# A change to a kernel

A Trainium2 kernel in raw Bass. Each change is traced through the code before it is run; then its result is given, and at the end why.

## The inputs

From the reference program:

~~~python
kernel_name = 'mk_xattn_ffn_d1_seqx_r8_18c863'
~~~

The reference program's inputs, by name, type and shape:

~~~text
x: float32 [8, 128, 512]
ctx_4096: float32 [8, 128, 512]
mask_1x1xSxS2_bk0: bool [1, 1, 128, 128]
L0_xattn_Wq: float32 [512, 4096]
L0_xattn_Wk: float32 [512, 1024]
L0_xattn_Wv: float32 [512, 1024]
L0_xattn_Wo: float32 [4096, 512]
L0_ffn_w1: float32 [1376, 512]
L0_ffn_w2: float32 [1376, 512]
L0_ffn_w3: float32 [512, 1376]
~~~

## The kernel

This version passes the check below. Parts that the changes do not touch are left out, as marked.

~~~python
import numpy as np
import concourse.bass as bass
import concourse.mybir as mybir
B, S, D = 8, 128, 512
TOK = B * S
KT = D // 128
NKV, G, DH = 8, 4, 128
NQ = NKV * G
HID = 1376
HT = -(-HID // 128)
HLAST = HID - 128 * (HT - 1)
BLK = 64
NFW = 11 * D
CH = 22 * BLK
MULT, CAP = 0.08838834764831845, 30.0
EPS = 1e-5
NF4_CODE = [-1.0, -0.6961928009986877, -0.5250730514526367, -0.39491748809814453, -0.28444138169288635,
            -0.18477343022823334, -0.09105003625154495, 0.0, 0.07958029955625534, 0.16093020141124725,
            0.24611230194568634, 0.33791524171829224, 0.44070982933044434, 0.5626170039176941,
            0.7229568362236023, 1.0]
def nf4_constants():
    code = np.array(NF4_CODE, np.float32)
    bounds = (code[:-1] + code[1:]) * np.float32(0.5)
    steps = []
    for i in range(15):
        d = np.float32(code[i + 1] - code[i])
        for c in (d, np.nextafter(d, np.float32(9)), np.nextafter(d, np.float32(-9))):
            if np.float32(code[i] + c) == code[i + 1]:
                steps.append(float(c))
                break
    assert len(steps) == 15
    return [float(b) for b in bounds], steps
def build(nc, x_d, ctx_t, wk_d, wv_d, wq_d, wo_d, nf_first, nf_rest, mask_t, table_d, out_d):
    from contextlib import ExitStack
    f32, f32r, u8 = mybir.dt.float32, mybir.dt.float32r, mybir.dt.uint8
    ALU, ACT, AX = mybir.AluOpType, mybir.ActivationFunctionType, mybir.AxisListType
    BOUNDS, STEPS = nf4_constants()
    ctx = ExitStack()
    with ctx:
        def sem(name):
            return ctx.enter_context(nc.semaphore(name))
        def sb(name, shape, dt=f32, where=ctx):
            return where.enter_context(nc.sbuf_tensor(name, shape, dt))
# ... lines 44 to 75 left out
        with ExitStack() as ffn:
# ... lines 77 to 81 left out
            hf = sb("hf", [128, 2, 512], f32, ffn)
            wgh = sb("wgh", [128, 2, 2, KT, 128], f32r, ffn)
            wgl = sb("wgl", [128, 2, 2, KT, 128], f32r, ffn)
        kcur = sb("kcur", [128, 2, 512])
        vcur = sb("vcur", [128, B, DH + 1])
        sw = sb("sw", [128, 2, 512])
        eb = sb("eb", [128, 2, 512])
        qT = sb("qT", [128, 2, G, 512])
        wqh = sb("wqh", [128, G, KT, 128], f32r)
        wql = sb("wql", [128, G, KT, 128], f32r)
        with ExitStack() as kv_phase:
            wch0 = sb("wch0", [128, KT, 512], f32r, kv_phase)
            wcl0 = sb("wcl0", [128, KT, 512], f32r, kv_phase)
            wch1 = sb("wch1", [128, KT, 512], f32r, kv_phase)
            wcl1 = sb("wcl1", [128, KT, 512], f32r, kv_phase)
        wch, wcl = [wch0, wch1], [wcl0, wcl1]
        woh0 = sb("woh0", [128, G, D], f32r)
        wol0 = sb("wol0", [128, G, D], f32r)
        ath = sb("ath", [128, 4, 512], f32r)
        atl = sb("atl", [128, 4, 512], f32r)
        vst = sb("vst", [128, 4, 512])
        with ExitStack() as context:
            cth = sb("cth", [128, KT, TOK], f32r, context)
            ctl = sb("ctl", [128, KT, TOK], f32r, context)
        sb("ffn_place", [128, 6144])
        woh1 = sb("woh1", [128, G, D], f32r)
        wol1 = sb("wol1", [128, G, D], f32r)
        woh, wol = [woh0, woh1], [wol0, wol1]
        ks_d = nc.dram_tensor("ks_scratch", (NKV, 2, 128, 512), f32, kind="Internal").ap()
        vs_d = nc.dram_tensor("vs_scratch", (NKV, 2, 128, B // 2, DH), f32, kind="Internal").ap()
        dq12 = nc.dram_tensor("dq12_scratch", (128, 2 * NFW), f32, kind="Internal").ap()
        dq3 = nc.dram_tensor("dq3_scratch", (128, NFW), f32, kind="Internal").ap()
        bank = [ctx.enter_context(nc.psum_tensor(f"bank{i}", [128, 512], f32)) for i in range(5)]
        avp = ctx.enter_context(nc.psum_tensor("avp", [128, 2, 512], f32))
        trp = ctx.enter_context(nc.psum_tensor("trp", [128, 512], f32))
        prj, prj2, lgp = [bank[0], bank[1]], [bank[2], bank[3]], bank[4]
        trg = [trp, lgp]
        tab_in, mask_in, x_in = sem("tab_in"), sem("mask_in"), sem("x_in")
        piece_in = [sem(f"piece_in{i}") for i in range(4)]
        early_in = [sem(f"early_in{i}") for i in range(8)]
        piece_hi, piece_lo, piece_lo_dve = sem("piece_hi"), sem("piece_lo"), sem("piece_lo_dve")
        k_out = [sem(f"k_out{i}") for i in range(8)]
        v_out = [sem(f"v_out{i}") for i in range(4)]
        k_in = [sem("k_in0"), sem("k_in1")]
        v_in = [sem("v_in0"), sem("v_in1")]
        nf_in, nf_step, nf_above, nf_out = sem("nf_in"), sem("nf_step"), sem("nf_above"), sem("nf_out")
        consts, masks, mask_count = sem("consts"), sem("masks"), sem("mask_count")
        ln_var, ln_guess, ln_step = sem("ln_var"), sem("ln_guess"), sem("ln_step")
        xn_done, xt_done, xt_hi, xt_lo = sem("xn_done"), sem("xt_done"), sem("xt_hi"), sem("xt_lo")
        proj_done, swapped, cos_done, sin_done, roped = (sem("proj_done"), sem("swapped"), sem("cos_done"),
                                                         sem("sin_done"), sem("roped"))
        vproj_done, v_copied = sem("vproj_done"), sem("v_copied")
        logits_done, tanh_done, exp_done, weights_done = (sem("logits_done"), sem("tanh_done"), sem("exp_done"),
                                                          sem("weights_done"))
        av_done, recip_done, an_done = sem("av_done"), sem("recip_done"), sem("an_done")
        at_done, at_hi, at_lo = sem("at_done"), sem("at_hi"), sem("at_lo")
        out_done, y_done = sem("out_done"), sem("y_done")
        wt_done, wt_hi, wt_lo = sem("wt_done"), sem("wt_hi"), sem("wt_lo")
        gate_done, silu_done, h_done, h_hi, h_lo = (sem("gate_done"), sem("silu_done"), sem("h_done"), sem("h_hi"),
                                                    sem("h_lo"))
        mask_step = sem("mask_step")
        down_done, final_done, stored = sem("down_done"), sem("final_done"), sem("stored")
        block = ctx.enter_context(nc.Block())
        def wait(eng, what, value):
            if not isinstance(value, int) or value > 0:
                eng.wait_ge(what, value)
        NSTEP = NKV * B
        NUNIT = NKV * 2 * G
        AHEAD = 6
        def unit_parts(u):
            return u // 8, u % 8 // 4, u % 4
        NK = 16
        WQ0, WO0 = 24, 28
        NF_STEPS = 20
        def split(eng, n):
            if isinstance(n, int) and n <= WO0:
                wait(eng, piece_lo, (n + 1) // 2)
                wait(eng, piece_lo_dve, n // 2)
            else:
                eng.wait_ge(piece_lo, n - WO0 // 2)
        def source(n):
            if 4 <= n < 12:
                return early[:, n - 4, :], early_in[n - 4], 16
            return stage[:, n % 4, :], piece_in[n % 4], 16 * (1 if n < 4 else n // 4 - 1)
        def parts(n):
            k, c = n % 4, n // 4
            if c in (0, 2):
                return cth[:, k, c * 256:c * 256 + 512], ctl[:, k, c * 256:c * 256 + 512]
            if c < 6:
                i = {1: 0, 3: 1, 4: 0, 5: 1}[c]
                return wch[i][:, k, :], wcl[i][:, k, :]
            return wqh[:, k, :, :].rearrange("p k n -> p (k n)"), wql[:, k, :, :].rearrange("p k n -> p (k n)")
        STAGED = 20
        UNITS = [(0, 0), (1, 0), (0, 1), (1, 1)] + [(t, half) for t in range(2, HT) for half in range(2)]
        def units_of(t):
            return UNITS.index((t, 1)) + 1
        def nf_keys(u):
            return range(9 * (u - 5) // 11, 9 * (u - 4) // 11) if u >= 5 else range(0)
        def nf_values(v):
            if v < 4:
                return 0, range(9 + 6 * v // 4, 9 + 6 * (v + 1) // 4)
            return 1, range(15 * (v - 7) // 9, 15 * (v - 6) // 9) if v >= 7 else range(0)
        def first_query(v):
            return {8: 0, 10: 1, 12: 2, 13: 3, 14: 4, 15: 5}.get(v)
        def nf_ffn(n):
            chunk, m = (10, n - 2) if n < 10 else (11, n - 11)
            return chunk, range(15 * m // 8, 15 * (m + 1) // 8) if 0 <= m < 8 else []
        def nf_head(b, last):
            if last:
                return [[], [0, 1], [2, 3, 4], [5, 6, 7], [8], [9], [10, 11], [12, 13, 14]][b]
            return {0: [], 7: [12, 13, 14]}.get(b, [2 * b - 2, 2 * b - 1])
        def wt_bank(n):
            return prj[n % 2] if n < 2 else trg[n % 2]
        def xt_bank(b):
            return prj[b % 2][:, :] if b < 4 else avp[:, b % 2, :]
        @block.sync
        def _(sp):
            def piece(n, src, slot):
                split(sp, n - 3)
                sp.dma_start(stage[:, slot, :], src).then_inc(piece_in[slot], 16)
            def first_piece(n):
                table, back = [(ctx_t, 0), (wk_d, 4), (ctx_t, 4), (wk_d, 8), (wv_d, 16), (wv_d, 16), (wq_d, WQ0)][n // 4]
                if n >= 12:
                    split(sp, n - 3 if n >= 16 else n - 11)
                dst, arrived, _ = source(n)
                sp.dma_start(dst, table[n - back]).then_inc(arrived, 16)
            def nf_load(src, c):
                wait(sp, nf_above, 15 * c)
                sp.dma_start(nfv[:, :], src).then_inc(nf_in, 16)
            def nf_store(dst, c):
                wait(sp, nf_step, NF_STEPS * c + NF_STEPS)
                sp.dma_start(dst, nfa[:, :]).then_inc(nf_out, 16)
            def k_store(u):
                wait(sp, roped, u + 1)
                c, half, kvl = u // 8, u % 8 // 4, u % 4
                sp.dma_start(ks_d[4 * c + kvl, half], qT[:, u % 8 // 4, u % 4, :]).then_inc(k_out[u % 8], 16)
            for n in range(12):
                first_piece(n)
            sp.dma_start(mt8[:, :], mask_t).then_inc(mask_in, 16)
            sp.dma_start(tab[:, :, :], table_d).then_inc(tab_in, 16)
            for n in range(12, 16):
                first_piece(n)
            sp.dma_start(y[:, :, :], x_d.rearrange("b s d -> s b d")).then_inc(x_in, 16)
            nf_load(nf_first[:, 0:CH], 0)
            for n in range(16, 20):
                first_piece(n)
            for u in range(8):
                k_store(u)
            for n in range(20, 24):
# ... lines 231 to 235 left out
            for v in range(16):
# ... lines 237 to 242 left out
                if v == 8:
# ... lines 244 to 247 left out
                    wait(sp, consts, 2)
                    sp.dma_start(kcur[:, 0, :], ks_d[0, 0]).then_inc(k_in[0], 16)
                    sp.dma_start(vcur[:, 0:4, 0:DH], vs_d[0, 0]).then_inc(v_in[0], 16)
                c, b = v // B, v % B
                wait(sp, v_copied, v + 1)
                sp.dma_start(vs_d[4 * c:4 * c + 4, b // 4, :, b % 4, :].rearrange("k t d -> t k d"),
                             vst[:, v % 4, :].rearrange("t (k d) -> t k d", k=4)).then_inc(v_out[v % 4], 16)
            for i in range(4):
                wait(sp, v_out[i], 64)
            def head_piece(p):
                kv, i = p // 8, p % 8
                if kv < NKV - 1:
                    src = wq_d[(kv + 1) * 4 + i] if i < 4 else wo_d[(kv + 1) * 4 + i - 4]
                    piece(32 + p, src, p % 4)
            def head(kv):
                last = kv == NKV - 1
                head_piece(8 * kv + 3)
                if kv > 0:
                    wait(sp, av_done, 8 * kv)
                    sp.dma_start(vcur[:, 4:8, 0:DH], vs_d[kv, 1]).then_inc(v_in[1], 16)
                nf_store(dq3[:, CH:2 * CH] if kv == 0 else dq12[:, (kv - 1) * CH:kv * CH], kv + 1)
                head_piece(8 * kv + 4)
                if not last:
                    wait(sp, logits_done, 8 * kv + 4)
                    sp.dma_start(kcur[:, 0, :], ks_d[kv + 1, 0]).then_inc(k_in[0], 16)
                head_piece(8 * kv + 5)
                head_piece(8 * kv + 6)
                if not last:
                    wait(sp, av_done, 8 * kv + 4)
                    sp.dma_start(vcur[:, 0:4, 0:DH], vs_d[kv + 1, 0]).then_inc(v_in[0], 16)
                head_piece(8 * kv + 7)
                if not last:
                    wait(sp, logits_done, 8 * kv + 8)
                    sp.dma_start(kcur[:, 1, :], ks_d[kv + 1, 1]).then_inc(k_in[1], 16)
                for p in range(8 * kv + 8, 8 * kv + 11):
                    head_piece(p)
                if last:
                    wait(sp, nf_out, 16 * 7)
                    for n in range(4):
                        weights_in(n)
                nf_load(nf_first[:, 3 * CH:4 * CH] if last else nf_rest[:, kv * CH:(kv + 1) * CH], kv + 3)
            def weights_in(n):
                if n < 4:
                    split(sp, 8 * NKV + 24)
                wait(sp, wt_done, n - 3)
                col = (n % 2) * NFW + (n // 2) * D
                sp.dma_start(stage[:, n % 4, :], dq12[:, col:col + D]).then_inc(piece_in[n % 4], 16)
            sp.dma_start(kcur[:, 1, :], ks_d[0, 1]).then_inc(k_in[1], 16)
            sp.dma_start(vcur[:, 4:8, 0:DH], vs_d[0, 1]).then_inc(v_in[1], 16)
            for p in range(3):
# ... lines 298 to 312 left out
            for n in range(HT):
                m = 2 * HT + n
                cols = 128 if n < HT - 1 else HLAST
                wait(sp, wt_done, m - 3)
                sp.dma_start(stage[:, m % 4, :].rearrange("p (i h) -> p i h", i=4)[:, :, 0:cols],
                             w3v[:, :, n * 128:n * 128 + cols]).then_inc(piece_in[m % 4], 16)
            for b in range(B):
                wait(sp, final_done, b + 1)
                sp.dma_start(out_d[b], y[:, b, :]).then_inc(stored, 16)
            wait(sp, stored, 16 * B)
        @block.tensor
        def _(pe):
            def three(out, pairs):
                n = len(pairs)
                for i, (wh, wl, mh, ml) in enumerate(pairs):
                    nc.tensor.matmul(out, wh, mh, start=i == 0, stop=False)
                    nc.tensor.matmul(out, wh, ml, start=False, stop=False)
                    last = nc.tensor.matmul(out, wl, mh, start=False, stop=i == n - 1)
                return last
            def transpose4(out, src, p=128):
                for i in range(4):
                    last = nc.tensor.transpose(out[0:p, i * 128:(i + 1) * 128], src(i), tab[:, 2, :])
                return last
            def q_unit(u):
                kv, half, g = unit_parts(u)
                if half == 0:
                    split(pe, WQ0 + g + 1 if kv == 0 else 8 * kv + 25 + g)
                wait(pe, cos_done, NK + u - 1)
                o, cs = prj[u % 2][:, :], slice(half * 512, (half + 1) * 512)
                for k in range(KT):
                    nc.tensor.matmul(o, wqh[:, g, k, :], xh[:, k, cs], start=k == 0, stop=False)
                    nc.tensor.matmul(o, wqh[:, g, k, :], xl[:, k, cs], start=False, stop=False)
                    last = nc.tensor.matmul(o, wql[:, g, k, :], xh[:, k, cs], start=False, stop=k == KT - 1)
                last.then_inc(proj_done, 1)
            def out_unit(j):
                kv, b = j // B, j % B
                if b == 0:
                    split(pe, 8 * kv + 32)
                pe.wait_ge(at_lo, j + 1)
                wait(pe, y_done, j - 1)
                o, slot = prj2[j % 2][:, :], j % 4
                wh, wl = woh[kv % 2], wol[kv % 2]
                for g in range(G):
                    ah, al = ath[:, slot, g * 128:(g + 1) * 128], atl[:, slot, g * 128:(g + 1) * 128]
                    nc.tensor.matmul(o, ah, wh[:, g, :], start=g == 0, stop=False)
                    nc.tensor.matmul(o, ah, wl[:, g, :], start=False, stop=False)
                    last = nc.tensor.matmul(o, al, wh[:, g, :], start=False, stop=g == G - 1)
                last.then_inc(out_done, 1)
            for u in range(NK):
                c, half, kvl = u // 8, u % 8 // 4, u % 4
                if u == 0:
                    split(pe, 8)
                if u == 4:
                    split(pe, 12)
                if u == 8:
                    split(pe, 16)
                wait(pe, cos_done, u - 1)
                cs = slice(half * 512, (half + 1) * 512)
                three(prj[u % 2][:, :], [(wch[c][:, k, kvl * 128:(kvl + 1) * 128], wcl[c][:, k, kvl * 128:(kvl + 1) * 128],
                                          cth[:, k, cs], ctl[:, k, cs]) for k in range(KT)]).then_inc(proj_done, 1)
                if u == 0:
                    pe.wait_ge(masks, 1)
                    pe.wait_ge(consts, 1)
                    nc.tensor.matmul(trp[:, 0:S], ones[:, :], maskf[:, :], start=True, stop=True)\
                        .then_inc(mask_count, 1)
                if 6 <= u < 14:
                    i = u - 6
                    pe.wait_ge(xn_done, i + 1)
                    wait(pe, xt_lo, i)
                    if i == 0:
                        pe.wait_ge(masks, 2)
                        pe.wait_ge(tab_in, 16)
                    transpose4(trp, lambda k: nrm[:, i % 2, k * 128:(k + 1) * 128]).then_inc(xt_done, 1)
            for v in range(16):
                c, b = v // B, v % B
                if v % B == 0:
                    split(pe, 20 + 4 * c)
                wait(pe, v_copied, v - 1)
                bs = slice(b * 128, (b + 1) * 128)
                three(prj2[v % 2][:, :], [(cth[:, k, bs], ctl[:, k, bs], wch[c][:, k, :], wcl[c][:, k, :])
                                          for k in range(KT)]).then_inc(vproj_done, 1)
                u = first_query(v)
                if u is not None:
                    pe.wait_ge(xt_lo, 8)
                    q_unit(u)
            def logits(j):
                kv, h, s = j // B, j % B // 4, j % 4
                if s == 0:
                    pe.wait_ge(roped, NK + 8 * kv + 4 * h + 4)
                    pe.wait_ge(k_in[h], 16 * kv + 16)
                wait(pe, weights_done, j)
                nc.tensor.matmul(lgp[:, :], kcur[:, h, s * 128:(s + 1) * 128],
                                 qT[:, h, :, s * 128:(s + 1) * 128], start=True, stop=True).then_inc(logits_done, 1)
            def weighted_values(j):
                kv, b = j // B, j % B
                pe.wait_ge(weights_done, j + 1)
                if b % 4 == 0:
                    pe.wait_ge(v_in[b // 4], 16 * kv + 16)
                wait(pe, an_done, j)
                for g in range(G):
                    av = nc.tensor.matmul(avp[:, g // 2, (g % 2) * (DH + 1):(g % 2 + 1) * (DH + 1)],
                                          eb[:, b % 2, g * 128:(g + 1) * 128], vcur[:, b, :],
                                          start=True, stop=True)
                av.then_inc(av_done, 1)
            def head(kv):
                last = kv == NKV - 1
                for b in range(B):
                    j = 8 * kv + b
                    weighted_values(j)
                    if j + AHEAD < NUNIT:
                        q_unit(j + AHEAD)
                    if j + 2 < NSTEP:
                        logits(j + 2)
                    pe.wait_ge(an_done, j + 1)
                    wait(pe, at_lo, j)
                    transpose4(trp, lambda g: nrm[:, b % 2, g * 128:(g + 1) * 128]).then_inc(at_done, 1)
                    if j > 0:
                        out_unit(j - 1)
                    if last and b in (3, 4):
                        weight_transposes(b - 3)
                    if last and b in (5, 6):
                        token_transposes(2 * b - 10)
                        token_transposes(2 * b - 9)
            def weight_transposes(n):
                pe.wait_ge(piece_in[n % 4], 16 * (STAGED + n // 4 + 1))
                if n < 2:
                    pe.wait_ge(cos_done, NK + NUNIT)
                elif n == 2:
                    pe.wait_ge(at_lo, NKV * B)
                elif n == 3:
                    pe.wait_ge(weights_done, NKV * B)
                else:
                    pe.wait_ge(wt_lo, n - 1)
                transpose4(wt_bank(n), lambda k: stage[:, n % 4, k * 128:(k + 1) * 128]).then_inc(wt_done, 1)
            def token_transposes(b):
                pe.wait_ge(xn_done, B + b + 1)
                if b < 2:
                    pe.wait_ge(wt_lo, b + 1)
                elif b == 4:
                    pe.wait_ge(an_done, NKV * B)
                if b in (2, 3, 6, 7):
                    pe.wait_ge(xt_lo, B + b - 1)
                transpose4(xt_bank(b), lambda k: sw[:, b % 2, k * 128:(k + 1) * 128]).then_inc(xt_done, 1)
# ... lines 456 to 459 left out
            def hidden(n, w):
                t, half = UNITS[n]
                cs = slice(half * 512, (half + 1) * 512)
                if w == 0:
                    pe.wait_ge(wt_lo, 2 * t + 2)
                    if n in (0, 2):
                        pe.wait_ge(xt_lo, B + 4 * (half + 1))
                    wait(pe, h_done, n - 1)
                return three((prj, prj2)[w][n % 2][:, :],
                             [(wgh[:, t % 2, w, k, :], wgl[:, t % 2, w, k, :], xh[:, k, cs], xl[:, k, cs])
                              for k in range(KT)])
            hidden(0, 0)
            weight_transposes(2)
            weight_transposes(3)
            out_unit(NSTEP - 1)
            token_transposes(4)
            token_transposes(5)
            pe.wait_ge(y_done, NSTEP - 1)
            hidden(0, 1).then_inc(gate_done, 1)
            hidden(1, 0)
            token_transposes(6)
            token_transposes(7)
            pe.wait_ge(y_done, NSTEP)
            hidden(1, 1).then_inc(gate_done, 1)
            weight_transposes(4)
# ... lines 485 to 492 left out
            def w3_transposes(n):
                m = 2 * HT + n
                p = 128 if n < HT - 1 else HLAST
                pe.wait_ge(piece_in[m % 4], 16 * (STAGED + m // 4 + 1))
                wait(pe, wt_lo, m - 1)
                transpose4(trg[m % 2], lambda i: stage[:, m % 4, i * 128:i * 128 + p], p).then_inc(wt_done, 1)
            def down(b, n, o):
                p = 128 if n < HT - 1 else HLAST
                ah, al = hh[0:p, n, b * 128:(b + 1) * 128], hl[0:p, n, b * 128:(b + 1) * 128]
                nc.tensor.matmul(o, ah, w3h[0:p, n, :], start=n == 0, stop=False)
                nc.tensor.matmul(o, ah, w3l[0:p, n, :], start=False, stop=False)
                return nc.tensor.matmul(o, al, w3h[0:p, n, :], start=False, stop=n == HT - 1)
            outs = [prj[0], prj[1], prj2[0], prj2[1]]
            w3_transposes(0)
            w3_transposes(1)
# ... lines 508 to 523 left out
        def _(act):
            def nf_above_bound(c, i):
                wait(act, nf_step, NF_STEPS * c + (4 if i < 2 else 3 + i))
                nc.scalar.activation(nfp[:, i % 2, :], nfv[:, :], ACT.Sign, bias=bnd[:, i:i + 1])\
                    .then_inc(nf_above, 1)
            def swap(ru, slot):
                act.wait_ge(proj_done, ru + 1)
                wait(act, roped, ru - 1)
                nc.scalar.activation(sw[0:64, slot, :], prj[slot][64:128, :], ACT.Copy)
                nc.scalar.activation(sw[64:128, slot, :], prj[slot][0:64, :], ACT.Copy).then_inc(swapped, 1)
            def high(n):
                slot = n % 4
                act.wait_ge(piece_in[slot], 16 * (n // 4 - 1))
                if n < 36:
                    hi = woh0[:, slot, :] if n < 32 else flat(wqh[:, slot, :, :])
                    act.wait_ge(*((vproj_done, 8) if n < 32 else (proj_done, NK + 5 + slot)))
                else:
                    kv = (n - 32) // 8
                    if n % 8 < 4:
                        hi = flat(wqh[:, slot, :, :])
                        act.wait_ge(proj_done, NK + 8 * kv + 5 + slot)
                    else:
                        hi = woh[(kv + 1) % 2][:, slot, :]
                        act.wait_ge(*((out_done, 8 * kv) if kv > 0 else (vproj_done, 16)))
                nc.scalar.activation(hi, stage[:, slot, :], ACT.Copy).then_inc(piece_hi, 1)
            def flat(ap):
                return ap.rearrange("p k n -> p (k n)")
            for u in range(NK):
                swap(u, u % 2)
                if 6 <= u < 14:
                    i = u - 6
                    act.wait_ge(xt_done, i + 1)
                    nc.scalar.activation(xh[:, :, i * 128:(i + 1) * 128],
                                         trp[:, :].rearrange("p (k t) -> p k t", k=KT), ACT.Copy).then_inc(xt_hi, 1)
                if u == 0:
                    act.wait_ge(consts, 3)
                for i in nf_keys(u):
                    nf_above_bound(0, i)
            for v in range(16):
                act.wait_ge(vproj_done, v + 1)
                wait(act, v_out[v % 4], 16 * (v // 4))
                nc.scalar.activation(vst[:, v % 4, :], prj2[v % 2][:, :], ACT.Copy).then_inc(v_copied, 1)
                chunk, bounds = nf_values(v)
                for i in bounds[0:1]:
                    nf_above_bound(chunk, i)
                u = first_query(v)
                if u is not None:
                    swap(NK + u, u % 2)
                for i in bounds[1:]:
                    nf_above_bound(chunk, i)
                if 9 <= v < 13:
                    high(28 + v - 9)
            def weights(j):
                act.wait_ge(logits_done, j + 1)
                nc.scalar.activation(lgp[:, :], lgp[:, :], ACT.Tanh, scale=MULT / CAP).then_inc(tanh_done, 1)
                act.wait_ge(tanh_done, j + 1)
                nc.scalar.activation(lgp[:, :], lgp[:, :], ACT.Exp, scale=CAP).then_inc(exp_done, 1)
            def head(kv):
                last = kv == NKV - 1
                for b in range(B):
                    j = 8 * kv + b
                    bounds = nf_head(b, last)
                    for i in bounds[0:1]:
                        nf_above_bound(kv + 2, i)
                    if not last:
                        high(32 + j)
                    if j + AHEAD < NUNIT:
                        swap(NK + j + AHEAD, (j + AHEAD) % 2)
                    if j + 2 < NSTEP:
                        weights(j + 2)
                    act.wait_ge(at_done, j + 1)
                    wait(act, out_done, j - 3)
                    nc.scalar.activation(ath[:, j % 4, :], trp[:, :], ACT.Copy).then_inc(at_hi, 1)
                    for i in bounds[1:]:
                        nf_above_bound(kv + 2, i)
                    if last and b == 5:
                        weight_hi(0)
                        weight_hi(1)
                        token_hi(0)
                        token_hi(1)
                    if last and b == 6:
                        token_hi(2)
                        token_hi(3)
            def weight_hi(n):
                act.wait_ge(wt_done, n + 1)
                if n >= 4:
                    act.wait_ge(gate_done, units_of(n // 2 - 2))
                nc.scalar.activation(wgh[:, n // 2 % 2, n % 2, :, :],
                                     wt_bank(n)[:, :].rearrange("p (k h) -> p k h", k=KT), ACT.Copy).then_inc(wt_hi, 1)
            def token_hi(b):
                act.wait_ge(xt_done, B + b + 1)
                nc.scalar.activation(xh[:, :, b * 128:(b + 1) * 128],
                                     xt_bank(b).rearrange("p (k t) -> p k t", k=KT), ACT.Copy).then_inc(xt_hi, 1)
            def silu(n):
                act.wait_ge(gate_done, n + 1)
                wait(act, h_done, n - 1)
                nc.scalar.activation(sg[:, n % 2, :], prj[n % 2][:, :], ACT.Silu).then_inc(silu_done, 1)
# ... lines 621 to 643 left out
            for n in range(HT):
                m = 2 * HT + n
                p = 128 if n < HT - 1 else HLAST
                act.wait_ge(wt_done, m + 1)
                if n == 0:
# ... lines 649 to 653 left out
        def _(dve):
            def as_f32(ap):
                return ap.bitcast(f32)
            def batches(table):
                return table.rearrange("p (o t) -> p o t", o=1).to_broadcast([128, 4, S])
            def blocks(ap):
                return ap.rearrange("p (b e) -> p b e", e=BLK)
            def spread(ap):
                return ap.rearrange("p (b o) -> p b o", o=1).to_broadcast([128, CH // BLK, BLK])
            def nf(c, i):
                if i == 0:
# ... lines 665 to 670 left out
                elif i == 1:
                    op = nc.vector.scalar_tensor_tensor(nfg[:, :], nfm[:, :], 0.0, nfm[:, :], ALU.is_equal, ALU.add)
                elif i == 2:
                    op = nc.vector.reciprocal(nfr[:, :], nfg[:, :])
                elif i == 3:
                    op = nc.vector.tensor_tensor(blocks(nfv[:, :]), blocks(nfv[:, :]), spread(nfr[:, :]), ALU.mult)
                else:
                    b = i - 4
                    dve.wait_ge(nf_above, 15 * c + b + 1)
                    if b == 0:
                        if not isinstance(c, int) or c > 0:
                            dve.wait_ge(nf_out, 16 * c)
                        op = nc.vector.tensor_scalar(nfa[:, :], nfp[:, 0, :], STEPS[0], NF4_CODE[0], ALU.mult, ALU.add)
                    else:
                        op = nc.vector.scalar_tensor_tensor(nfa[:, :], nfp[:, b % 2, :], STEPS[b], nfa[:, :],
                                                            ALU.mult, ALU.add)
                op.then_inc(nf_step, 1)
            def cos_part(ru, slot, dst, cos):
                dve.wait_ge(swapped, ru + 1)
                nc.vector.tensor_tensor(dst.rearrange("p (b t) -> p b t", b=4),
                                        prj[slot][:, :].rearrange("p (b t) -> p b t", b=4), batches(cos), ALU.mult)\
                    .then_inc(cos_done, 1)
            nc.vector.memset(ones[:, :], 1.0).then_inc(consts, 1)
# ... lines 694 to 698 left out
            def first_piece(n):
                src, arrived, value = source(n)
                hi, lo = parts(n)
                if n == 16:
                    dve.wait_ge(proj_done, 8)
                if n == 20:
                    dve.wait_ge(proj_done, 16)
                dve.wait_ge(arrived, value)
                nc.vector.tensor_copy(hi, src).then_inc(piece_hi, 1)
                if n % 2:
                    dve.wait_ge(piece_hi, n + 1)
                    nc.vector.tensor_tensor(lo, src, as_f32(hi), ALU.subtract).then_inc(piece_lo_dve, 1)
# ... lines 711 to 718 left out
            dve.wait_ge(mask_step, 2)
            nc.vector.tensor_tensor(maskf[:, :], maskf[:, :], nomask[:, :], ALU.add)
            nc.vector.tensor_tensor(cosq[:, :], tab[:, 0, :], keep[:, :], ALU.mult)
            nc.vector.tensor_tensor(sinq[:, :], tab[:, 1, :], keep[:, :], ALU.mult).then_inc(masks, 1)
            def ln_moments(k, tokens, ahead=0):
                for b in tokens[ahead:]:
                    last = nc.vector.bn_stats(stat[:, b, :], y[:, b, :])
                last.then_inc(ln_step, 1)
                dve.wait_ge(ln_step, 6 * k + 1)
                for b in tokens:
                    last = nc.vector.bn_aggr(mv[:, b, :], stat[:, b, :])
                last.then_inc(ln_step, 1)
                dve.wait_ge(ln_step, 6 * k + 2)
                bs = slice(tokens[0], tokens[-1] + 1)
                nc.vector.tensor_scalar(veps[:, bs], mv[:, bs, 1], EPS, None, ALU.add).then_inc(ln_var, 1)
            def ln_rstd(k, tokens):
                bs = slice(tokens[0], tokens[-1] + 1)
                dve.wait_ge(ln_guess, k + 1)
                nc.vector.tensor_tensor(corr[:, bs], guess[:, bs], guess[:, bs], ALU.mult).then_inc(ln_step, 1)
                dve.wait_ge(ln_step, 6 * k + 3)
                nc.vector.tensor_tensor(corr[:, bs], corr[:, bs], veps[:, bs], ALU.mult).then_inc(ln_step, 1)
                dve.wait_ge(ln_step, 6 * k + 4)
                nc.vector.tensor_scalar(corr[:, bs], corr[:, bs], -0.5, 1.5, ALU.mult, ALU.add).then_inc(ln_step, 1)
                dve.wait_ge(ln_step, 6 * k + 5)
                nc.vector.tensor_tensor(rstd[:, bs], guess[:, bs], corr[:, bs], ALU.mult).then_inc(ln_step, 1)
                dve.wait_ge(ln_step, 6 * k + 6)
            def ln_stats(k, tokens):
                ln_moments(k, tokens)
                ln_rstd(k, tokens)
            def normalise(b, to):
                nc.vector.tensor_scalar(to[:, b % 2, :], y[:, b, :], mv[:, b, 0:1], rstd[:, b:b + 1],
                                        ALU.subtract, ALU.mult).then_inc(xn_done, 1)
            def token_lo(b, round, src):
                dve.wait_ge(xt_hi, 8 * round + b + 1)
                ts = slice(b * 128, (b + 1) * 128)
                nc.vector.tensor_tensor(xl[:, :, ts], src.rearrange("p (k t) -> p k t", k=KT),
                                        as_f32(xh[:, :, ts]), ALU.subtract).then_inc(xt_lo, 1)
# ... lines 756 to 770 left out
                    normalise(0, nrm)
                    normalise(1, nrm)
                if 6 <= u < 14:
                    i = u - 6
                    token_lo(i, 0, trp[:, :])
                    if i + 2 < B:
                        dve.wait_ge(xt_done, i + 1)
                        normalise(i + 2, nrm)
                if 8 <= u < 12:
                    first_piece(u + 8)
                if u == 4:
                    for i in range(4):
                        nf(0, i)
                for i in nf_keys(u):
                    nf(0, 4 + i)
            for n in range(20, 24):
                first_piece(n)
            for v in range(16):
                if v < 4:
                    first_piece(24 + v)
                if v == 6:
                    for i in range(3):
                        nf(1, i)
                chunk, bounds = nf_values(v)
                for i in bounds[0:1]:
                    nf(chunk, 4 + i)
                u = first_query(v)
                if u is not None:
                    _, half, g = unit_parts(u)
                    dve.wait_ge(k_out[4 * half + g], 32)
                    cos_part(NK + u, u % 2, qT[:, half, g, :], cosq[:, :])
                for i in bounds[1:]:
                    nf(chunk, 4 + i)
            def mask(j):
                dve.wait_ge(exp_done, j + 1)
                wait(dve, av_done, j - 1)
                nc.vector.tensor_tensor(eb[:, j % 2, :].rearrange("p (g t) -> p g t", g=G),
                                        lgp[:, :].rearrange("p (g t) -> p g t", g=G),
                                        maskf[:, :].rearrange("p (o t) -> p o t", o=1).to_broadcast([128, G, S]),
                                        ALU.mult).then_inc(weights_done, 1)
            def add_out(unit):
                dve.wait_ge(out_done, unit + 1)
                nc.vector.tensor_tensor(y[:, unit % 8, :], prj2[unit % 2][:, :], y[:, unit % 8, :], ALU.add)\
                    .then_inc(y_done, 1)
            def head(kv):
                last = kv == NKV - 1
                for b in range(B):
                    j = 8 * kv + b
                    if j > 1:
                        add_out(j - 2)
                    dve.wait_ge(av_done, j + 1)
                    nc.vector.reciprocal(rs[:, :].rearrange("p (a c) -> p a c", a=2),
                                         avp[:, :, DH:2 * (DH + 1):DH + 1]).then_inc(recip_done, 1)
                    dve.wait_ge(recip_done, j + 1)
                    nc.vector.tensor_tensor(
                        nrm[:, b % 2, :].rearrange("p (a c d) -> p a c d", a=2, c=2),
                        avp[:, :, 0:2 * (DH + 1)].rearrange("p a (c d) -> p a c d", c=2)[:, :, :, 0:DH],
                        rs[:, :].rearrange("p (a c o) -> p a c o", a=2, c=2).to_broadcast([128, 2, 2, DH]),
                        ALU.mult).then_inc(an_done, 1)
                    bounds = nf_head(b, last)
                    before = max(1, len(bounds) - 1)
                    for i in bounds[:before]:
                        nf(kv + 2, 4 + i)
                    if b == 0:
                        for i in range(3):
                            nf(kv + 2, i)
                    u = j + AHEAD
                    if u < NUNIT:
                        _, half, g = unit_parts(u)
                        if u < 8:
                            dve.wait_ge(k_out[u], 32)
                        cos_part(NK + u, u % 2, qT[:, half, g, :], cosq[:, :])
                    for i in bounds[before:]:
                        nf(kv + 2, 4 + i)
                    dve.wait_ge(at_hi, j + 1)
                    nc.vector.tensor_tensor(atl[:, j % 4, :], trp[:, :], as_f32(ath[:, j % 4, :]),
                                            ALU.subtract).then_inc(at_lo, 1)
                    if j + 2 < NSTEP:
                        mask(j + 2)
                    if last and b == 4:
                        dve.wait_ge(y_done, NSTEP - 5)
                        ln_stats(1, range(0, 2))
                        normalise(0, sw)
                        normalise(1, sw)
                    if last and b == 5:
                        weight_lo(0)
                        weight_lo(1)
                        dve.wait_ge(y_done, NSTEP - 4)
                        ln_moments(2, range(2, 4))
                        for i in range(2):
                            token_lo(i, 1, xt_bank(i))
                        ln_rstd(2, range(2, 4))
                        normalise(2, sw)
                        normalise(3, sw)
                    if last and b == 6:
                        token_lo(2, 1, xt_bank(2))
                        token_lo(3, 1, xt_bank(3))
            def weight_lo(n):
                dve.wait_ge(wt_hi, n + 1)
                nc.vector.tensor_tensor(wgl[:, n // 2 % 2, n % 2, :, :],
                                        wt_bank(n)[:, :].rearrange("p (k h) -> p k h", k=KT),
                                        as_f32(wgh[:, n // 2 % 2, n % 2, :, :]), ALU.subtract).then_inc(wt_lo, 1)
            mask(0)
            mask(1)
            for kv in range(NKV):
                head(kv)
            add_out(NSTEP - 2)
            dve.wait_ge(y_done, NSTEP - 1)
            ln_stats(3, range(4, 6))
            normalise(4, sw)
            normalise(5, sw)
            weight_lo(2)
            weight_lo(3)
            add_out(NSTEP - 1)
            dve.wait_ge(y_done, NSTEP)
            ln_stats(4, range(6, B))
            for b in range(4, 6):
                token_lo(b, 1, xt_bank(b))
                normalise(b + 2, sw)
            def hidden(n):
                t, half = UNITS[n]
                dve.wait_ge(silu_done, n + 1)
                wait(dve, h_lo, n - 1)
                nc.vector.tensor_tensor(hf[:, n % 2, :], prj2[n % 2][:, :], sg[:, n % 2, :], ALU.mult)\
                    .then_inc(h_done, 1)
                dve.wait_ge(h_done, n + 1)
                nc.vector.tensor_copy(hh[:, t, half * 512:(half + 1) * 512], hf[:, n % 2, :]).then_inc(h_hi, 1)
# ... lines 898 to 915 left out
            for n in range(HT):
                m = 2 * HT + n
                p = 128 if n < HT - 1 else HLAST
                dve.wait_ge(wt_hi, m + 1)
                nc.vector.tensor_tensor(w3l[0:p, n, :].rearrange("h (a r q) -> h a q r", a=2, q=2),
                                        trg[m % 2][0:p, :].rearrange("h (a q r) -> h a q r", a=2, q=2),
                                        as_f32(w3h[0:p, n, :]).rearrange("h (a r q) -> h a q r", a=2, q=2),
                                        ALU.subtract).then_inc(wt_lo, 1)
            outs = [prj[0], prj[1], prj2[0], prj2[1]]
            for b in range(B):
                dve.wait_ge(down_done, b + 1)
                nc.vector.tensor_tensor(y[:, b, :], outs[b % 4][:, :], y[:, b, :], ALU.add).then_inc(final_done, 1)
        @block.gpsimd
        def _(pool):
            def low(slot, hi, lo, n):
                pool.wait_ge(piece_hi, n + 1)
                nc.gpsimd.tensor_tensor(lo, stage[:, slot, :], hi.bitcast(f32), ALU.subtract).then_inc(piece_lo, 1)
            def flat(ap):
                return ap.rearrange("p k n -> p (k n)")
            def rope(ru, slot, dst, sin):
                pool.wait_ge(swapped, ru + 1)
                part = sw[:, slot, :].rearrange("p (b t) -> p b t", b=4)
                nc.gpsimd.tensor_tensor(part, part, sin.rearrange("p (o t) -> p o t", o=1).to_broadcast([128, 4, S]),
                                        ALU.mult).then_inc(sin_done, 1)
                pool.wait_ge(cos_done, ru + 1)
                pool.wait_ge(sin_done, ru + 1)
                nc.gpsimd.tensor_tensor(dst, dst, sw[:, slot, :], ALU.add).then_inc(roped, 1)
            def first_low(n):
                pool.wait_ge(piece_hi, n + 1)
                hi, lo = parts(n)
                nc.gpsimd.tensor_tensor(lo, source(n)[0], hi.bitcast(f32), ALU.subtract).then_inc(piece_lo, 1)
            def power(k, tokens):
                pool.wait_ge(ln_var, k + 1)
                bs = slice(tokens[0], tokens[-1] + 1)
                nc.gpsimd.tensor_tensor(guess[:, bs], veps[:, bs], half_neg[:, bs], ALU.pow).then_inc(ln_guess, 1)
            def nf_scale(c, i, what, by):
                pool.wait_ge(nf_step, NF_STEPS * c + i)
                blocks = what[:, :].rearrange("p (b e) -> p b e", e=BLK)
                nc.gpsimd.tensor_tensor(blocks, blocks, by[:, :].rearrange("p (b o) -> p b o", o=1)
                                        .to_broadcast([128, CH // BLK, BLK]), ALU.mult).then_inc(nf_step, 1)
# ... lines 956 to 971 left out
            def query_rope(u):
                _, half, g = unit_parts(u)
                rope(NK + u, u % 2, qT[:, half, g, :], sinq[:, :])
# ... lines 975 to 979 left out
            def head(kv):
                last = kv == NKV - 1
                for b in range(B):
                    j, slot = 8 * kv + b, b % 4
                    if b == 0:
                        nf_scale(kv + 1, 19, nfa, nfm)
                        nf_scale(kv + 2, 3, nfv, nfr)
                    if not last and b < 4:
                        low(slot, flat(wqh[:, slot, :, :]), flat(wql[:, slot, :, :]), 32 + j)
                    elif not last:
                        low(slot, woh[(kv + 1) % 2][:, slot, :], wol[(kv + 1) % 2][:, slot, :], 32 + j)
                    if j + AHEAD < NUNIT:
                        query_rope(j + AHEAD)
                    if last and b == 4:
                        power(1, range(0, 2))
                    if last and b == 5:
                        power(2, range(2, 4))
# ... lines 997 to 1010 left out
def kernel(x, ctx_4096, mask_1x1xSxS2_bk0, L0_xattn_Wq, L0_xattn_Wk, L0_xattn_Wv, L0_xattn_Wo,
# ... lines 1012 to 1030 left out
    phase = np.tile(np.arange(S, dtype=np.float32)[None, :] * inv[:, None], (2, 1)).astype(np.float32)
# ... lines 1032 to 1036 left out
    args = [nc.dram_tensor(name, a.shape, mybir.dt.from_np(a.dtype), kind="ExternalInput").ap()
            for name, a in arrays.items()]
    out = nc.dram_tensor("out", (B, S, D), mybir.dt.float32, kind="ExternalOutput").ap()
    build(nc, *args, out)
    r = run_bass_kernel_spmd(nc, [arrays], core_ids=[0])
    return r.results[0]["out"]
~~~

## The check

Each version is built for the chip and then run in the instruction-level simulator with its race detector on. The run must end, and the outputs must be finite and agree with the reference within bounds. A version can fail by a data race, a semaphore race, a deadlock, NaN or inf, wrong values, a read of memory that it has not written, or a refusal by the build. The simulator fills memory that was never written with NaN and refuses most reads of bytes that still belong to an earlier tile.

## Change 1, to the kernel above

~~~diff
--- before.py
+++ after.py
@@ -116,6 +116,7 @@
         trp = ctx.enter_context(nc.psum_tensor("trp", [128, 512], f32))
         prj, prj2, lgp = [bank[0], bank[1]], [bank[2], bank[3]], bank[4]
         trg = [trp, lgp]
+        lgs = [lgp, prj2[1]]
         tab_in, mask_in, x_in = sem("tab_in"), sem("mask_in"), sem("x_in")
         piece_in = [sem(f"piece_in{i}") for i in range(4)]
         early_in = [sem(f"early_in{i}") for i in range(8)]
@@ -190,6 +191,8 @@
             if last:
                 return [[], [0, 1], [2, 3, 4], [5, 6, 7], [8], [9], [10, 11], [12, 13, 14]][b]
             return {0: [], 7: [12, 13, 14]}.get(b, [2 * b - 2, 2 * b - 1])
+        def out_bank(j):
+            return prj2[1] if j == NSTEP - 1 else prj2[0]
         def wt_bank(n):
             return prj[n % 2] if n < 2 else trg[n % 2]
         def xt_bank(b):
@@ -349,8 +352,10 @@
                 if b == 0:
                     split(pe, 8 * kv + 32)
                 pe.wait_ge(at_lo, j + 1)
-                wait(pe, y_done, j - 1)
-                o, slot = prj2[j % 2][:, :], j % 4
+                wait(pe, y_done, j)
+                if j == NSTEP - 1:
+                    pe.wait_ge(weights_done, NSTEP)
+                o, slot = out_bank(j)[:, :], j % 4
                 wh, wl = woh[kv % 2], wol[kv % 2]
                 for g in range(G):
                     ah, al = ath[:, slot, g * 128:(g + 1) * 128], atl[:, slot, g * 128:(g + 1) * 128]
@@ -400,8 +405,8 @@
                 if s == 0:
                     pe.wait_ge(roped, NK + 8 * kv + 4 * h + 4)
                     pe.wait_ge(k_in[h], 16 * kv + 16)
-                wait(pe, weights_done, j)
-                nc.tensor.matmul(lgp[:, :], kcur[:, h, s * 128:(s + 1) * 128],
+                wait(pe, weights_done, j - 1)
+                nc.tensor.matmul(lgs[j % 2][:, :], kcur[:, h, s * 128:(s + 1) * 128],
                                  qT[:, h, :, s * 128:(s + 1) * 128], start=True, stop=True).then_inc(logits_done, 1)
             def weighted_values(j):
                 kv, b = j // B, j % B
@@ -575,9 +580,9 @@
                     high(28 + v - 9)
             def weights(j):
                 act.wait_ge(logits_done, j + 1)
-                nc.scalar.activation(lgp[:, :], lgp[:, :], ACT.Tanh, scale=MULT / CAP).then_inc(tanh_done, 1)
+                nc.scalar.activation(lgs[j % 2][:, :], lgs[j % 2][:, :], ACT.Tanh, scale=MULT / CAP).then_inc(tanh_done, 1)
                 act.wait_ge(tanh_done, j + 1)
-                nc.scalar.activation(lgp[:, :], lgp[:, :], ACT.Exp, scale=CAP).then_inc(exp_done, 1)
+                nc.scalar.activation(lgs[j % 2][:, :], lgs[j % 2][:, :], ACT.Exp, scale=CAP).then_inc(exp_done, 1)
             def head(kv):
                 last = kv == NKV - 1
                 for b in range(B):
@@ -805,12 +810,12 @@
                 dve.wait_ge(exp_done, j + 1)
                 wait(dve, av_done, j - 1)
                 nc.vector.tensor_tensor(eb[:, j % 2, :].rearrange("p (g t) -> p g t", g=G),
-                                        lgp[:, :].rearrange("p (g t) -> p g t", g=G),
+                                        lgs[j % 2][:, :].rearrange("p (g t) -> p g t", g=G),
                                         maskf[:, :].rearrange("p (o t) -> p o t", o=1).to_broadcast([128, G, S]),
                                         ALU.mult).then_inc(weights_done, 1)
             def add_out(unit):
                 dve.wait_ge(out_done, unit + 1)
-                nc.vector.tensor_tensor(y[:, unit % 8, :], prj2[unit % 2][:, :], y[:, unit % 8, :], ALU.add)\
+                nc.vector.tensor_tensor(y[:, unit % 8, :], out_bank(unit)[:, :], y[:, unit % 8, :], ALU.add)\
                     .then_inc(y_done, 1)
             def head(kv):
                 last = kv == NKV - 1
~~~

### Trace

1. The diff, hunk by hunk.
- `lgs = [lgp, prj2[1]]`: a second name over bank4 and bank3.
- `out_bank(j)`: output unit 31 goes to bank3, every other unit to bank2.
- `out_unit`: waits `y_done` >= j instead of j-1, adds `weights_done` >= 32 for j = 31, and takes its bank from `out_bank`.
- `logits`: waits `weights_done` >= j-1 instead of j, and writes `lgs[j % 2]`.
- `weights`: Tanh and Exp run in place in `lgs[j % 2]`.
- `mask` reads `lgs[j % 2]`; `add_out` reads `out_bank(unit)`.
No semaphore, tensor or shape is added.

2. Operands. bank3 is [128, 512] f32, one 2 KiB bank, the same shape as bank4. TensorE writes it, ScalarE reads and writes it as f32, and VectorE reads it with `maskf` from SBUF, so one PSUM input. In `add_out`, the other input `y` is in SBUF. Each logits matmul has `start=True, stop=True` and covers all 512 columns. Legality closes here.

3. Output units in bank2. Unit 0: `wait(pe, y_done, 0)` is skipped. The last earlier user of bank2 is v = 14, copied by ACT before it reaches `head`. `at_lo` >= 1 follows `at_hi` 1, which ACT increments after that copy, so unit 0 is ordered. Unit 1 waits `y_done` >= 1. A middle unit, 15, waits `y_done` >= 15, so `add_out(14)` has read bank2. Can this stall? PE issues `out_unit(j-1)` in trip j, and DVE runs `add_out(j-2)` at the top of trip j, which gives `y_done` = j-1. That needs `out_done` j-1, from the previous PE trip. No cycle.

4. The last unit. Unit 31 writes bank3, where logits 31 lived. `weights_done` >= 32 is met after `mask(31)`, issued in DVE trip 29. `y_done` >= 31 comes from `add_out(30)` right after the heads. Then `hidden(0, 1)` writes `prj2[0]` after `y_done` >= 31, and `hidden(1, 1)` writes `prj2[1]` after `y_done` >= 32. Both reuses are closed by those waits.

5. Steady state of the logits. logits(2) writes bank4 after `weights_done` >= 1, so `mask(0)` has read it. logits(3) writes bank3 after `weights_done` >= 2. logits(16) waits 15, meaning masks 0 to 14; logits(31) waits 30, meaning masks 0 to 29, the last reader of bank3 being `mask(29)`. ACT's `weights(j)` waits `logits_done` >= j+1, Exp waits `tanh_done` >= j+1, and `mask` waits `exp_done` >= j+1. Each bank is handed round in full. `weight_transposes(3)` on bank4 waits `weights_done` 32, which covers logits 30.

6. Does earlier logits issue upset `qT`? Unit 8's cos part overwrites half 0, g = 0 in DVE trip 2. `mask(3)` was issued in trip 1 and waited for `exp_done` 4, so logits 0 to 3 have finished reading. Unit 12 in trip 6 comes after `mask(7)`. `kcur` reloads wait `logits_done` 8kv+4 and 8kv+8. Those close.

7. First trips: who last used bank3 before logits(1)? In the value loop, v = 15 writes `prj2[v % 2]` = `prj2[1]`, and ACT reads it with `activation(vst[:, v % 4, :], prj2[v % 2][:, :], ACT.Copy).then_inc(v_copied, 1)`, raising `v_copied` to 16. What PE wait before logits(1) requires that copy?
- `wait(pe, weights_done, j - 1)` with j = 1 is value 0, and `wait` emits nothing.
- s = 1, so the `roped` and `k_in` waits are not in logits(1).
- PE's last `v_copied` wait is at v = 15: >= 14, that is v = 0 to 13.

8. Indirect orders. After the v = 15 matmuls PE runs `q_unit(5)`, half 1, so no `split`; it waits `cos_done` >= NK + 4 = 20, which is units 0 to 3. Unit 3's cos part needs `swapped` 20, from ACT's swap at v = 13. ACT's order then is copy 14, swap 4, copy 15, swap 5, so `cos_done` 20 does not imply copy 15.
logits(0) waits `roped` >= 20, again unit 3, whose Pool `rope` waits `swapped` and `cos_done` 20 and its own `sin_done`. That also traces back to v = 13.
It also waits `k_in[0]` >= 16. SP issues that load in the `v == 8` branch, ahead of its wait for `v_copied` 9. Could a line left out there wait for `v_copied` 16? ACT's copy 12 needs `v_out[0]` >= 48, which includes the store of v = 8 that SP issues later; such a wait would have stopped the passing kernel. So this path gives no order with copy 15 either.

9. The left-out lines. The calls of logits(0) and logits(1) stand in lines left out, partly left out: kernel. `head` issues only logits(j+2), so logits 0 and 1 must be issued before `weighted_values(0)` and `weighted_values(1)`. Inside `head(0)`, that first one waits `weights_done` >= 1, so logits 0 must precede it; the `j + 2` pattern and DVE's `mask(0)`, `mask(1)` before its heads put both ahead. The old code had no need for a `v_copied` 16 wait there, since bank4 was not used by the value loop, and the diff adds none. Pool's query order is partly left out as well; no printed line makes unit 3's rope follow copy 15.

10. Is the pair really a conflict? ACT's copy 15 reads all 128 partitions of bank3, and logits(1) writes the same bytes. The copy may also be held by `wait(act, v_out[v % 4], 48)`, a DMA completion PE never waits for. The Trainium skill's PSUM page says TensorE writing while ScalarE reads the same bank and quadrant is a collision, which the hardware does not arbitrate. In-order MATMULs protect PE's own v = 15 write but say nothing about ACT's read. Twelve q_unit(5) matmuls in between give time, not an order.

11. Weighing. The steady ring, the output bank and the tail are ordered by `weights_done` and `y_done`, and no stall appears. The handover of bank3 from value projection 15 to logits 1 has no visible wait: ACT's copy 15 and PE's logits(1) are unordered. The forecast is a data race on `prj2[1]`, at the entry to the attention heads; wrong values would need the schedule to actually cross, so they rank lower. The remaining doubt is an unseen wait in the left-out call lines.

Verdict before the run: it fails with a data race (chance of passing: 10 in 100).

### Result

The version failed with a data race.

~~~text
PsumBankConflict: PSUM bank conflict (core 0): Activation READ(bank3) and the earlier PE WRITE(bank3) both use PSUM bank 3, partitions 0-31, and nothing orders them: the earlier instruction is PE instruction #491 and engine Activation is only synchronized with PE instructions through #477.
Prior Instruction I-1083 :  PE Matmult out=[dt.float32@bank3_set:[[512, 128], [1, 512]]] in=[dt.float32@qT_set+128:[[4096, 128], [512, 4], [1, 128]], dt.float32@kcur_set+128:[[1024, 128], [1, 128]]] start_tensor_calc=True stop_tensor_calc=True tile_size=(128, 128) tile_position=(0, 0)  update:S[logits_done]++1
Current Instruction I-5017 : ACT Activation wait:S[v_out3]>=48 out=[dt.float32@vst_set+1536:[[2048, 128], [1, 512]]] in=[dt.float32@bank3_set:[[512, 128], [1, 512]], 0, 1, 0] func=ActivationFunctionType.Copy  update:S[v_copied]++1
~~~

## Trying a fix

Step 7 found this. The earlier PE WRITE(bank3), #491, is logits(1); the Activation READ is copy 15, waiting v_out3 >= 48. ACT's known PE point, #477, precedes that write. PE must wait for v_copied 16 before logits(1), the first to take bank3.

~~~diff
--- before.py
+++ after.py
@@ -406,4 +406,6 @@
                     pe.wait_ge(roped, NK + 8 * kv + 4 * h + 4)
                     pe.wait_ge(k_in[h], 16 * kv + 16)
+                if j == 1:
+                    pe.wait_ge(v_copied, 16)
                 wait(pe, weights_done, j - 1)
                 nc.tensor.matmul(lgs[j % 2][:, :], kcur[:, h, s * 128:(s + 1) * 128],
~~~

Copy 15 raises v_copied to 16, so logits(1) can write bank3 only after that read. Copy 15 needs v = 15 projected and the stores before it, none of which needs logits(1) in the printed lines. The number gap from #477 to #491 fits two logits after twelve q_unit(5) matmuls, so a stall is unlikely. A second conflict over bank2 or bank3 in left-out lines is the remaining risk. Chance of passing: 88 in 100.

The patched version passed the check.

The run confirms that `pe.wait_ge(v_copied, 16)` removes the reported pair and brings in no stall or second fault that the check sees; the patched version was not run on a chip. It cures the fault with a real order. It gives up the overlap of logits(1), and of the PE work behind it, with copy 15. The lines that call logits(1) are left out, so the forecast's view of a stall partly rested on them.

## Why change 1 failed

A bank taken over from an earlier phase is free only when the last read of it by another engine has completed. Here that is ACT's copy of `prj2[15 % 2]`, and `v_copied` 16 is its completion. Before the change bank 4 took the logits, and bank 3's next PE write was out_unit(1), behind `at_lo` >= 2, after ACT's value loop.

A chip could be harmed too: if copy 15 ran after logits(1), an overwritten projection would reach `vst`. By the PSUM page of the Trainium skill, a TensorE write that overlaps a ScalarE read there collides, and the read can return wrong data. No chip run is shown.

The trace in hindsight. The forecast was right. Steps 7, 8 and 10 decided it: the wait of value 0, the indirect routes that give no order with copy 15, and the DMA wait that can hold the copy. Step 9 inferred the early calls of logits 0 and 1 from left-out lines; the message bears out the early logits(1), and settles step 11's doubt about an unseen wait. One count needs correcting: `NSTEP = NKV * B` is 64, so the last output unit is 63, not the 31 of steps 1 and 4, and its wait is `weights_done` >= 64, met after `mask(63)` in DVE trip 61. The `y_done` waits 31 and 32 of step 4 are 63 and 64. In step 5 the sentence on logits(31) holds, but `weight_transposes(3)` waits `weights_done` 64, not 32, which covers logits 62. The argument keeps its form with those numbers. The patched version keeps the ring and the tail unchanged and passes, which supports them.

To carry over. When a ring of PSUM banks is extended over a bank from an earlier phase, check that the first write into it is ordered, directly or through other waits, after the other engine's last read there, above all where the steady-state wait works out to zero on the first trips.
